# A change to a kernel

A Trainium2 kernel in raw Bass. Each change is traced through the code before it is run; then its result is given, and at the end why.

## The inputs

The reference program's inputs, by name, type and shape:

~~~text
L0_attn_x: float32 [8, 1024, 256]
L0_attn_W_in: float32 [256, 512]
L0_attn_b_in: float32 [512]
L0_attn_conv_w: float32 [256, 1, 4]
L0_attn_conv_b: float32 [256]
L0_attn_W_bc: float32 [256, 32]
L0_attn_b_bc: float32 [32]
L0_attn_W_dt: float32 [256, 256]
L0_attn_b_dt: float32 [256]
L0_attn_A_log: float32 [256, 16]
L0_attn_D: float32 [256]
L0_attn_W_out: float32 [256, 256]
L0_attn_b_out: float32 [256]
L0_attn_ln_g: float32 [256]
L0_attn_ln_b: float32 [256]
L0_ffn_gate_w: float32 [256, 8]
L0_ffn_w1: float32 [8, 256, 512]
L0_ffn_b1: float32 [8, 512]
L0_ffn_ln1_g: float32 [8, 512]
L0_ffn_ln1_b: float32 [8, 512]
L0_ffn_w2: float32 [8, 512, 256]
L0_ffn_b2: float32 [8, 256]
L0_ffn_ln_g: float32 [256]
L0_ffn_ln_b: float32 [256]
~~~

## The kernel

This version passes the check below. Parts that the changes do not touch are left out, as marked.

~~~python
import numpy as np
import concourse.bass as bass
from concourse import mybir
from contextlib import ExitStack, contextmanager
ALU = mybir.AluOpType
ACT = mybir.ActivationFunctionType
AX = mybir.AxisListType
F32 = mybir.dt.float32
BF16 = mybir.dt.bfloat16
I32 = mybir.dt.int32
BATCH, SEQ, DIM, STATE, TAPS = 8, 1024, 256, 16, 4
EXPERTS, HIDDEN = 8, 512
P = 128
EPS = 1e-5
KD = DIM // P
KH = HIDDEN // P
TOKENS = BATCH * SEQ
TILES = TOKENS // P
CHUNK = 512
TPC = CHUNK // P
CHUNKS = TOKENS // CHUNK
PAIRS = STATE // 2
SORTED = 2 * TILES + EXPERTS
LAG = 2
FFN_TURNS = SORTED + LAG
MAMBA_TURNS = CHUNKS * PAIRS
LOADED = FFN_TURNS + 2
GROUP = 8
TURNS = TILES // GROUP
PARTS = 3
BC = 2 * STATE
TASKS = ["ssm0", "ssm1", "gate0", "bc", "dt0", "dt1", "gate1", None]
OUT_TURNS = [3, 4]
CONV_TURN = TASKS.index("ssm1") + 1
DT_TAKEN = TASKS.index("dt1") + 1
CONSTS = 21
class Chain:
    def __init__(self, eng, sem):
        self.eng, self.sem, self.base, self.n = eng, sem, 0, 0
    def mark(self, ins):
        ins.then_inc(self.sem, 1)
        self.n += 1
    def wait(self):
        self.eng.wait_ge(self.sem, self.base + self.n)
    @contextmanager
    def turn(self, i, turns, per_turn):
        base, n = self.base, self.n
        self.base, self.n = base + n + i * per_turn, 0
        yield
        assert self.n == per_turn, (self.n, per_turn)
        self.base, self.n = base, n + turns * per_turn
def build_program(nc, x, W_in, b_in, conv_w, conv_b, W_bc, b_bc, W_dt, b_dt, A_log, D_skip, W_out, b_out,
# ... lines 53 to 55 left out
    xnT_d = nc.dram_tensor("xnT_d", [CHUNKS + 2, P, KD * CHUNK], F32).ap()
    sorted_x = nc.dram_tensor("sorted_x", [LOADED * P, DIM], F32).ap()
    sorted_y = nc.dram_tensor("sorted_y", [FFN_TURNS * P, DIM], F32).ap()
    mamba_d = nc.dram_tensor("mamba_d", [TOKENS + CHUNK, DIM], F32).ap()
    b1_parts_d = nc.dram_tensor("b1_parts_d", [PARTS, EXPERTS * HIDDEN], BF16).ap()
    b2_parts_d = nc.dram_tensor("b2_parts_d", [PARTS, EXPERTS * DIM], BF16).ap()
    ctx = ExitStack()
    with ctx:
        def sb(name, shape, dt=F32):
            return ctx.enter_context(nc.sbuf_tensor(name, shape, dt))
        def pb(name, shape):
            return ctx.enter_context(nc.psum_tensor(name, shape, F32))
        def sem(name):
            return ctx.enter_context(nc.semaphore(name))
# ... lines 70 to 84 left out
        b_bc_sb = sb("b_bc_sb", [PARTS * BC, 1])
        A_sb = sb("A_sb", [P, KD, STATE])
        D_sb = sb("D_sb", [P, KD])
        diagD = sb("diagD", [P, KD, P])
        ident = sb("ident", [P, P])
        before = sb("before", [P, P])
# ... lines 91 to 102 left out
            def __init__(self, tensor, size):
                self.tensor, self.size, self.at = tensor, size, 0
            def take(self, *shape):
                n = int(np.prod(shape))
                v = self.tensor[:, self.at:self.at + n]
                self.at += n
                assert self.at <= self.size, (self.at, self.size)
                if len(shape) == 2:
                    return v.rearrange("p (a b) -> p a b", a=shape[0])
                if len(shape) == 3:
                    return v.rearrange("p (a b c) -> p a b c", a=shape[0], b=shape[1])
                return v
# ... lines 115 to 119 left out
        h_sb = scan_area.take(2, KD, CHUNK)
        hC = scan_area.take(2, KD, CHUNK)
        xT_in = scan_area.take(KD, CHUNK)
        gate_silu = [scan_area.take(KD, CHUNK) for _ in range(2)]
# ... lines 124 to 154 left out
        place_f = early.take(TILES, 2)
        h_last = sb("h_last", [P, KD, STATE])
        xin = sb("xin", [P, DIM])
        ffn_xT = sb("ffn_xT", [P, KD, P])
        h_norm = sb("h_norm", [P, HIDDEN])
        h_T = sb("h_T", [P, KH, P])
# ... lines 161 to 175 left out
        psTr = [psH, psT]
        names = """gate_zero w_small w_mamba w_ffn w_end biases_in b_split b_split_out b_rows_in consts_pool zeros_ready
            zero_fill x_in ve_ready sqrt_ready xn_ready tr_ready T_copied logits_done xT_store0 xT_store1
            scores_ready exp_ready chosen_ready counts_ready placed scattered dve_chain A_exp diag_ready
            xT_loaded ssm_ready gate_ready xpad_free xpad_ready gate_raw gate_done conv_ready xc_ready bc_ready
            bc_taken dt_ready bcp_ready soft_taken soft_exp soft_ready dtx_ready seed_done repB_ready repC_ready
            B_copied exp_done dbx_done scan_done hC_done sum_done y_gated out_ready mo_copied mo_stored
            xin_loaded xin_T xT_copied h_ready bn_done var_ready ve_h rstd_ready norm_done hT_done gelu_done
            y_ready y_copied y_stored pool_consts
            ex_in0 ex_in1 ey_in0 ey_in1 e_chain e_var e_sqrt e_done0 e_done1 e_store0 e_store1""".split()
        S = {n: sem(n) for n in names}
        block = ctx.enter_context(nc.Block())
        def column(v, k):
            return v.rearrange("(k p o) -> k p o", p=P, o=1)[k]
        def everywhere(v):
            return v.rearrange("(a n) -> a n", a=1).to_broadcast([P, v.shape[0]])
# ... lines 192 to 209 left out
        W_SMALL, W_MAMBA = 16 * len(small_loads), 16 * len(mamba_loads)
        W_FFN = 16 * (len(w1_loads) + len(w2_loads) + len(rep_loads))
        @block.sync
        def _(sp):
# ... lines 214 to 230 left out
            for k in range(2):
                sp.dma_start(xnT_d[CHUNKS + k].rearrange("p (n d) -> p n d", d=DIM),
                             y_out[:, :].rearrange("p (a d) -> p a d", a=1).to_broadcast([P, KD * CHUNK // DIM, DIM])
                             ).then_inc(S["zero_fill"], 16)
# ... lines 235 to 247 left out
            def load_tile(t):
                sp.wait_ge(S["xin_T"], t)
                sp.dma_start(xin[:, :], sorted_x[bass.ds(t * P, P), :]).then_inc(S["xin_loaded"], 16)
            def store_tile(u):
                sp.wait_ge(S["y_copied"], u + 1)
                sp.dma_start(sorted_y[bass.ds(u * P, P), :], y_out[:, :]).then_inc(S["y_stored"], 16)
            def load_chunk(g):
                sp.dma_start(xT_in, xnT_d[bass.ds(g, 1)].rearrange("o p (k t) -> p (o k) t", k=KD)).then_inc(S["xT_loaded"], 16)
            def store_mamba(c):
                sp.wait_ge(S["mo_copied"], 2 * c + 2)
                sp.dma_start(mamba_d[bass.ds(c * CHUNK, CHUNK), :].rearrange("(q p) d -> p q d", p=P),
                             mo_stage[:, :].rearrange("p (q d) -> p q d", d=DIM)).then_inc(S["mo_stored"], 16)
# ... lines 260 to 266 left out
            with sp.Fori(0, BATCH) as b:
                for half in range(2):
                    for pr in range(PAIRS):
                        c = b * 2 + half
                        u = c * PAIRS + pr
                        load_tile(u + 2)
# ... lines 273 to 275 left out
                        if pr == TASKS.index("gate1"):
                            sp.wait_ge(S["gate_ready"], 2 * c + 4)
                            load_chunk(c + 2)
            store_mamba(CHUNKS)
            with sp.Fori(MAMBA_TURNS, FFN_TURNS) as u:
                load_tile(u + 2)
                store_tile(u)
            sp.wait_ge(S["xin_loaded"], 16 * LOADED)
            sp.wait_ge(S["xT_loaded"], 16 * (CHUNKS + 2))
            sp.wait_ge(S["mo_stored"], 16 * (CHUNKS + 1) + 16)
            sp.wait_ge(S["exp_done"], CHUNKS * STATE + 2)
            sp.wait_ge(S["dbx_done"], CHUNKS * STATE + 2 + 2)
            for dst, src in end_loads:
                sp.dma_start(dst, src).then_inc(S["w_end"], 16)
            with sp.Fori(0, TILES // 4) as j:
                for q in range(2):
                    t0 = (j * 2 + q) * (2 * P)
                    sp.wait_ge(S[f"e_done{q}"], j + 1)
                    sp.dma_start(ex[q], x[bass.ds(t0, 2 * P), :].rearrange("(n p) d -> p n d", p=P)).then_inc(S[f"ex_in{q}"], 16)
                    sp.dma_start(emo[q], mamba_d[bass.ds(t0 + CHUNK, 2 * P), :].rearrange("(n p) d -> p n d", p=P)).then_inc(S[f"ex_in{q}"], 16)
            sp.wait_ge(S["e_store0"], 16 * TILES // 4 + 16)
            sp.wait_ge(S["e_store1"], 16 * TILES // 4 + 16)
        @block.gpsimd
        def _(pool):
            pool.memset(y_out[:, :], 0.0).then_inc(S["zeros_ready"], 1)
            for k in range(2):
                pool.memset([ident, before][k][:, :], 0.0 if k == 0 else 1.0).then_inc(S["pool_consts"], 1)
            pool.memset(pick[:, :, :], 0.0).then_inc(S["pool_consts"], 1)
            pool.wait_ge(S["pool_consts"], 3)
            pool.affine_select(out=ident[:, :], in_=ident[:, :], compare_op=ALU.not_equal, fill=1.0, base=0,
                               pattern=[[-1, P]], channel_multiplier=1).then_inc(S["pool_consts"], 1)
            pool.affine_select(out=before[:, :], in_=before[:, :], compare_op=ALU.is_gt, fill=0.0, base=0,
                               pattern=[[1, P]], channel_multiplier=-1).then_inc(S["pool_consts"], 1)
            for r in range(PARTS):
                pool.wait_ge(S["pool_consts"], 5 + r)
                pool.affine_select(out=pick[:, :, :], in_=pick[:, :, :], compare_op=ALU.not_equal, fill=1.0,
                                   base=-BC * r, pattern=[[-1, BC], [0, P]], channel_multiplier=1
                                   ).then_inc(S["pool_consts"], 1)
            pool.memset(ones[:, :], 1.0).then_inc(S["pool_consts"], 1)
            pool.memset(ones_bf[:, :], 1.0).then_inc(S["pool_consts"], 1)
            pool.memset(eps_col[:, :], EPS).then_inc(S["pool_consts"], 1)
            pool.memset(half_neg[:, :], -0.5).then_inc(S["pool_consts"], 1)
            pool.memset(h_norm[:, :], 0.0).then_inc(S["pool_consts"], 1)
            pool.memset(h_T[:, :, :], 0.0).then_inc(S["pool_consts"], 1)
            pool.memset(ones_e, 1.0).then_inc(S["pool_consts"], 1)
            pool.memset(not_first, 1.0).then_inc(S["pool_consts"], 1)
            pool.memset(expert_of[:, 0:LAG], 0).then_inc(S["pool_consts"], 1)
            for v, step in ((iota_e[:, :], 1), (iota_tile[:, :], P), (slots, 1)):
                pool.iota(v, pattern=[[step, v.shape[1]]], base=0, channel_multiplier=0,
                          allow_small_or_imprecise_dtypes=True).then_inc(S["pool_consts"], 1)
            pool.wait_ge(S["pool_consts"], CONSTS - 1)
            pool.memset(not_first[:, :, 0:1], 0.0).then_inc(S["pool_consts"], 1)
            pool.wait_ge(S["zero_fill"], 16 * 6)
            pool.wait_ge(S["placed"], 1)
            for i in range(TILES):
                for k in range(2):
                    pool.indirect_dma_start(
                        out=sorted_x, out_offset=bass.IndirectOffsetOnAxis(ap=place[:, i, k:k + 1], axis=0),
                        in_=xn_all[:, i, :], in_offset=None).then_inc(S["scattered"], 16)
            pool.sem_inc(S["dbx_done"], 2)
            pool.memset(gate_silu[1], 0.0).then_inc(S["gate_zero"], 1)
            def inflow_of(s, n, k, g):
                pool.wait_ge(S["B_copied"], s + 1 + 1)
                pool.wait_ge(S["scan_done"], s + 1)
                if n == 0:
                    pool.wait_ge(S["dtx_ready"], g + 1)
                pool.tensor_tensor(inflow[:, k], dtx, B_rep[:, k].rearrange("p (a t) -> p a t", a=1).to_broadcast([P, KD, CHUNK]),
                                   ALU.mult).then_inc(S["dbx_done"], 1)
            def rstd_of(u):
                pool.wait_ge(S["var_ready"], u + 1)
                pool.tensor_tensor(hve[:, :], hmv[:, 1:2], eps_col[:, :], ALU.add).then_inc(S["ve_h"], 1)
                pool.wait_ge(S["ve_h"], u + 1)
                pool.tensor_tensor(hrs[:, :], hve[:, :], half_neg[:, :], ALU.pow).then_inc(S["rstd_ready"], 1)
            for k in range(2):
                inflow_of(k, k, k, 0)
            with pool.Fori(0, BATCH) as b:
                for half in range(2):
                    for pr in range(PAIRS):
                        c = b * 2 + half
                        s = c * STATE + pr * 2
                        inflow_of(s + 2, (pr * 2 + 2) % STATE, 0, c + 1)
                        rstd_of(c * PAIRS + pr)
                        inflow_of(s + 3, (pr * 2 + 3) % STATE, 1, c + 1)
            with pool.Fori(MAMBA_TURNS, FFN_TURNS) as u:
                rstd_of(u)
            pool.wait_ge(S["y_stored"], 16 * FFN_TURNS + 16)
            pool.wait_ge(S["mo_stored"], 16 * (CHUNKS + 1) + 16)
            pool.wait_ge(S["xT_loaded"], 16 * (CHUNKS + 2))
            pool.wait_ge(S["exp_done"], CHUNKS * STATE + 2)
            pool.wait_ge(S["dbx_done"], CHUNKS * STATE + 2 + 2)
            for u in range(TILES // 2):
                if u >= 2:
                    pool.wait_ge(S[f"e_done{u % 2}"], u // 2 + 1)
                for t in range(2):
                    for k, dst in enumerate((ey1, ey2)):
                        pool.indirect_dma_start(
                            out=dst[u % 2][:, t, :], out_offset=None, in_=sorted_y,
                            in_offset=bass.IndirectOffsetOnAxis(ap=place_y[:, 2 * u + t, k:k + 1], axis=0)
                        ).then_inc(S[f"ey_in{u % 2}"], 16)
        @block.scalar
        def _(act):
            act.sem_inc(S["B_copied"], 1)
            for name in ("xT_store0", "xT_store1", "e_store0", "e_store1"):
                act.sem_inc(S[name], 16)
            for dst, src in small_loads:
                act.dma_start(dst, src).then_inc(S["w_small"], 16)
            act.wait_ge(S["pool_consts"], CONSTS)
            with act.Fori(0, TURNS) as j:
                act.wait_ge(S["ve_ready"], j + 1)
                nc.scalar.activation(rstd[:, bass.ds(j * GROUP, GROUP)], mean_var[:, bass.ds(j * GROUP, GROUP), 1],
                                     ACT.Sqrt, bias=eps_col[:, 0:1]).then_inc(S["sqrt_ready"], 1)
                for q in range(GROUP):
                    half, t = q // TPC, q % TPC
                    if t == 0:
                        act.wait_ge(S[f"xT_store{half}"], j * 16 + 16)
                    act.wait_ge(S["tr_ready"], j * GROUP + q + 1 + 1)
                    nc.scalar.activation(stage_T[half][:, :, t, :], psTr[q % 2][:, 0:KD * P].rearrange("p (k t) -> p k t", k=KD),
                                         ACT.Copy).then_inc(S["T_copied"], 1)
                    if t == TPC - 1:
                        act.wait_ge(S["T_copied"], j * GROUP + q + 1)
                        act.dma_start(xnT_d[bass.ds(j * 2 + half, 1)].rearrange("o p n -> p (o n)"),
                                      stage_T[half].rearrange("p k t n -> p (k t n)")).then_inc(S[f"xT_store{half}"], 16)
            act.wait_ge(S["scores_ready"], 1)
            nc.scalar.activation(probs, scratch, ACT.Exp).then_inc(S["exp_ready"], 1)
            act.wait_ge(S["w_small"], W_SMALL)
            nc.scalar.activation(A_sb[:, :, :], A_sb[:, :, :], ACT.Exp).then_inc(S["A_exp"], 1)
            act.wait_ge(S["A_exp"], 1)
            nc.scalar.activation(A_sb[:, :, :], A_sb[:, :, :], ACT.Copy, scale=-1.0).then_inc(S["A_exp"], 1)
            act.wait_ge(S["A_exp"], 2)
            act.sem_inc(S["gelu_done"], 1)
            act.wait_ge(S["gate_zero"], 1)
            act.sem_inc(S["gate_done"], 1)
            def copy_B(s, k):
                act.wait_ge(S["repB_ready"], s + 1)
                act.wait_ge(S["dbx_done"], s + 1)
                nc.scalar.activation(B_rep[:, k], psB[:, :], ACT.Copy).then_inc(S["B_copied"], 1)
            def decay_of(s, n, k, g, par):
                if n == 0:
                    act.wait_ge(S["dtx_ready"], g + 1)
                act.wait_ge(S["scan_done"], s + 1)
                for hd in range(KD):
                    e = nc.scalar.activation(decay[:, k, hd], dt_sb[par][:, hd], ACT.Exp, scale=A_sb[:, hd, n:n + 1])
                e.then_inc(S["exp_done"], 1)
            def copy_xT(t):
                act.wait_ge(S["xin_T"], t + 1)
                nc.scalar.activation(ffn_xT[:, :, :], psX[:, 0:KD * P].rearrange("p (k t) -> p k t", k=KD), ACT.Copy
                                     ).then_inc(S["xT_copied"], 1)
            def copy_y(u):
                act.wait_ge(S["y_ready"], u + 1)
                act.wait_ge(S["y_stored"], u * 16 + 16)
                nc.scalar.activation(y_out[:, :], psX[:, 0:DIM], ACT.Copy).then_inc(S["y_copied"], 1)
            def gelu(u):
                e = act.value_load(expert_of[0:1, bass.ds(u - 1 + LAG, 1)], min_val=0, max_val=EXPERTS - 1)
                act.wait_ge(S["hT_done"], u + 1)
                for k in range(KH):
                    a = nc.scalar.activation(h_T[:, k, :], psT[:, k * P:(k + 1) * P], ACT.Gelu,
                                             scale=g1_T[:, bass.ds(e * KH + k, 1)], bias=be1_T[:, bass.ds(e * KH + k, 1)])
                a.then_inc(S["gelu_done"], 1)
            def take(name, g, par):
                hd = int(name[-1]) if name[-1].isdigit() else 0
                if name[:3] == "ssm":
                    act.wait_ge(S["ssm_ready"], 2 * g + hd + 1)
                    act.wait_ge(S["xpad_free"], g + 1)
                    nc.scalar.activation(xpad[:, hd, TAPS - 1:], psX[:, :], ACT.Identity,
                                         bias=b_in_sb[:, hd:hd + 1]).then_inc(S["xpad_ready"], 1)
                elif name[:4] == "gate":
                    act.wait_ge(S["gate_ready"], 2 * g + hd + 1)
                    nc.scalar.activation(gate_silu[par][:, hd], psX[:, :], ACT.Identity,
                                         bias=b_in_sb[:, KD + hd:KD + hd + 1]).then_inc(S["gate_raw"], 1)
                elif name[:2] == "dt":
                    act.wait_ge(S["dt_ready"], 2 * g + hd + 1)
                    nc.scalar.activation(mid[:, hd], psX[:, :], ACT.Abs, bias=b_dt_sb[:, hd:hd + 1])
                    nc.scalar.activation(dt_sb[par][:, hd], psX[:, :], ACT.Relu, bias=b_dt_sb[:, hd:hd + 1]
                                         ).then_inc(S["soft_taken"], 1)
            def conv_silu(g):
                act.wait_ge(S["conv_ready"], g + 1)
                nc.scalar.activation(x_conv, mid, ACT.Silu).then_inc(S["xc_ready"], 1)
            def gate_silu_of(g, par):
                act.wait_ge(S["gate_raw"], 2 * g + 2)
                nc.scalar.activation(gate_silu[par], gate_silu[par], ACT.Silu).then_inc(S["gate_done"], 1)
            def soft_exp(g):
                act.wait_ge(S["soft_taken"], 2 * g + 2)
                nc.scalar.activation(mid, mid, ACT.Exp, scale=-1.0).then_inc(S["soft_exp"], 1)
            def soft_ln(g):
                act.wait_ge(S["soft_exp"], g + 1)
                nc.scalar.activation(mid, mid, ACT.Ln, bias=1.0).then_inc(S["soft_ready"], 1)
            def copy_mo(c, o):
                act.wait_ge(S["out_ready"], 2 * c + o + 1)
                if o == 0:
                    act.wait_ge(S["mo_stored"], c * 16 + 16)
                nc.scalar.activation(mo_stage[:, o * CHUNK:(o + 1) * CHUNK], psT[:, :], ACT.Copy).then_inc(S["mo_copied"], 1)
            for name in ("ssm0", "ssm1", "gate0", "gate1"):
                take(name, 0, 0)
            conv_silu(0)
            gate_silu_of(0, 0)
            take("dt0", 0, 0)
            take("dt1", 0, 0)
            soft_exp(0)
            soft_ln(0)
            for k in range(2):
                copy_B(k, k)
                decay_of(k, k, k, 0, 0)
            copy_xT(0)
            with act.Fori(0, BATCH) as b:
                for half in range(2):
                    for pr in range(PAIRS):
                        c = b * 2 + half
                        u = c * PAIRS + pr
                        s = c * STATE + pr * 2
                        g, ahead = c + 1, 1 - half
                        state = [(pr * 2 + 2 + k) % STATE for k in range(2)]
                        par = half if pr < PAIRS - 1 else ahead
                        if pr > 0:
                            if TASKS[pr - 1] == "gate0":
                                act.wait_ge(S["y_gated"], g)
                            if TASKS[pr - 1] is not None:
                                take(TASKS[pr - 1], g, ahead)
                            if pr - 1 in OUT_TURNS:
                                copy_mo(c, OUT_TURNS.index(pr - 1))
                        copy_B(s + 2, 0)
                        copy_y(u)
                        decay_of(s + 2, state[0], 0, g, par)
                        copy_xT(u + 1)
                        if pr == DT_TAKEN:
                            soft_exp(g)
                            soft_ln(g)
                        gelu(u)
                        if pr == CONV_TURN:
                            act.wait_ge(S["seed_done"], g + 1)
                            conv_silu(g)
                        if pr == PAIRS - 1:
                            gate_silu_of(g, ahead)
                        copy_B(s + 3, 1)
                        decay_of(s + 3, state[1], 1, g, par)
            for o in range(2):
                copy_mo(CHUNKS, o)
            with act.Fori(MAMBA_TURNS, FFN_TURNS) as u:
                copy_y(u)
                copy_xT(u + 1)
                gelu(u)
            with act.Fori(0, TILES // 4) as j:
                for q in range(2):
                    act.wait_ge(S["e_var"], j * 2 + q + 1)
                    nc.scalar.activation(ers[q], emv[q][:, :, :, 1], ACT.Sqrt, bias=eps_col[:, 0:1]).then_inc(S["e_sqrt"], 1)
                    act.wait_ge(S[f"e_done{q}"], j + 1 + 1)
                    act.dma_start(out[bass.ds((j * 2 + q) * (2 * P), 2 * P), :].rearrange("(n p) d -> p n d", p=P), eo[q]
                                  ).then_inc(S[f"e_store{q}"], 16)
        @block.tensor
        def _(pe):
            for name, ahead in (("tr_ready", 1), ("sum_done", 2)):
                pe.sem_inc(S[name], ahead)
            pe.wait_ge(S["pool_consts"], CONSTS)
            pe.wait_ge(S["w_small"], W_SMALL)
            def logits_of(j, q):
                t = j * GROUP + q
                pe.wait_ge(S["T_copied"], t + 1)
                for k in range(KD):
                    m = nc.tensor.matmul(psX[:, bass.ds(t * EXPERTS, EXPERTS)], stage_T[q // TPC][:, k, q % TPC, :],
                                         gate_sb[:, k, :], start=(k == 0), stop=(k == KD - 1))
                m.then_inc(S["logits_done"], 1)
            with pe.Fori(0, TURNS) as j:
                for q in range(GROUP):
                    pe.wait_ge(S["xn_ready"], j * GROUP + q + 1)
                    if q >= 2:
                        pe.wait_ge(S["T_copied"], j * GROUP + q - 1)
                    for k in range(KD):
                        m = nc.tensor.transpose(psTr[q % 2][:, k * P:(k + 1) * P],
                                                xn_turn[:, q, k * P:(k + 1) * P],
                                                ident[:, :])
                    m.then_inc(S["tr_ready"], 1)
                    if q >= 1:
                        logits_of(j, q - 1)
                logits_of(j, GROUP - 1)
            pe.wait_ge(S["chosen_ready"], 1)
            nc.tensor.matmul(psY[:, 0:CHUNK], before[:, :], scratch.rearrange("p t e -> p (t e)"), start=True, stop=True)
            nc.tensor.matmul(psY[:, CHUNK:], ones[:, :], scratch.rearrange("p t e -> p (t e)"), start=True, stop=True
                             ).then_inc(S["counts_ready"], 1)
            pe.wait_ge(S["w_mamba"], W_MAMBA)
            pe.wait_ge(S["w_ffn"], W_FFN)
            pe.wait_ge(S["b_rows_in"], 32)
            pe.wait_ge(S["diag_ready"], KD)
            def transpose_x(t):
                pe.wait_ge(S["xin_loaded"], 16 * (t + 1))
                for k in range(KD):
                    m = nc.tensor.transpose(psX[:, k * P:(k + 1) * P], xin[:, k * P:(k + 1) * P], ident[:, :])
                m.then_inc(S["xin_T"], 1)
            def transpose_h(u):
                pe.wait_ge(S["norm_done"], u + 1)
                pe.wait_ge(S["gelu_done"], u + 1)
                for k in range(KH):
                    m = nc.tensor.transpose(psT[:, k * P:(k + 1) * P], h_norm[:, k * P:(k + 1) * P], ident[:, :])
                m.then_inc(S["hT_done"], 1)
            def up(t):
                e = pe.value_load(expert_of[0:1, bass.ds(t + LAG, 1)], min_val=0, max_val=EXPERTS - 1)
                pe.wait_ge(S["xT_copied"], t + 1)
                pe.wait_ge(S["norm_done"], t + 1)
                for k in range(KD):
                    nc.tensor.matmul(psH[:, :], ffn_xT[:, k, :], w1_sb[:, bass.ds(e, 1), k, :].rearrange("p o h -> p (o h)"),
                                     start=(k == 0), stop=False)
                nc.tensor.matmul(psH[:, :], ones_bf[:, :], b1_rows[:, bass.ds(e, 1), :].rearrange("p o h -> p (o h)"),
                                 start=False, stop=True).then_inc(S["h_ready"], 1)
            def down(u, taken=None, g=None):
                e = pe.value_load(expert_of[0:1, bass.ds(u, 1)], min_val=0, max_val=EXPERTS - 1)
                if taken is not None:
                    wait_taken(taken, g)
                pe.wait_ge(S["xT_copied"], u + 1)
                pe.wait_ge(S["gelu_done"], u + 1)
                for k in range(KH):
                    nc.tensor.matmul(psX[:, 0:DIM], h_T[:, k, :], w2_sb[:, bass.ds(e, 1), k, :].rearrange("p o d -> p (o d)"),
                                     start=(k == 0), stop=False)
                nc.tensor.matmul(psX[:, 0:DIM], ones_bf[:, :], b2_rows[:, bass.ds(e, 1), :].rearrange("p o d -> p (o d)"),
                                 start=False, stop=True).then_inc(S["y_ready"], 1)
            def spread_B(s, n, par, g):
                if n == 0:
                    pe.wait_ge(S["bcp_ready"], g + 1)
                pe.wait_ge(S["B_copied"], s + 1)
                nc.tensor.matmul(psB[:, :], pick[:, n, :], bc_parts[par], start=True, stop=True).then_inc(S["repB_ready"], 1)
            def spread_C(s, n, k, par):
                pe.wait_ge(S["hC_done"], s + 1)
                nc.tensor.matmul(psC[:, k * CHUNK:(k + 1) * CHUNK], pick[:, n + STATE, :], bc_parts[par],
                                 start=True, stop=True).then_inc(S["repC_ready"], 1)
            def add_up(s, k):
                pe.wait_ge(S["hC_done"], s + 2 + 1)
                for hd in range(KD):
                    m = nc.tensor.matmul(psY[:, hd * CHUNK:(hd + 1) * CHUNK], ident[:, :], hC[:, k, hd],
                                         start=False, stop=True, skip_group_check=True)
                m.then_inc(S["sum_done"], 1)
            def seed():
                for hd in range(KD):
                    m = nc.tensor.matmul(psY[:, hd * CHUNK:(hd + 1) * CHUNK], diagD[:, hd, :], x_conv[:, hd], start=True, stop=True)
                m.then_inc(S["seed_done"], 1)
            def project(dst, weights, src, done):
                for k in range(KD):
                    m = nc.tensor.matmul(dst, weights[k], src[:, k], start=(k == 0), stop=(k == KD - 1))
                m.then_inc(S[done], 1)
            def task(name, g):
                hd = int(name[-1]) if name[-1].isdigit() else 0
                if name[:3] == "ssm":
                    pe.wait_ge(S["xT_loaded"], 16 * (g + 1))
                    project(psX[:, :], [W_in_sb[:, k, hd * P:(hd + 1) * P] for k in range(KD)], xT_in, "ssm_ready")
                elif name[:4] == "gate":
                    project(psX[:, :], [W_in_sb[:, k, DIM + hd * P:DIM + (hd + 1) * P] for k in range(KD)], xT_in, "gate_ready")
                elif name == "bc":
                    pe.wait_ge(S["xc_ready"], g + 1)
                    project(psX[0:PARTS * BC, :], [W_bc_sb[:, k, :, :].rearrange("p r n -> p (r n)") for k in range(KD)],
                            x_conv, "bc_ready")
                elif name[:2] == "dt":
                    project(psX[:, :], [W_dt_sb[:, k, hd * P:(hd + 1) * P] for k in range(KD)], x_conv, "dt_ready")
            def wait_taken(name, g):
                sem_of, count = {"ssm0": ("xpad_ready", 2 * g + 1), "ssm1": ("xpad_ready", 2 * g + 2),
                                 "gate0": ("gate_raw", 2 * g + 1), "gate1": ("gate_raw", 2 * g + 2),
                                 "bc": ("bc_taken", g + 1),
                                 "dt0": ("soft_taken", 2 * g + 1), "dt1": ("soft_taken", 2 * g + 2)}[name]
                pe.wait_ge(S[sem_of], count)
            def out_half(o):
                for q in range(2):
                    for k in range(KD):
                        at = (o * 2 + q) * P
                        m = nc.tensor.matmul(psT[:, q * DIM:(q + 1) * DIM], gated[:, k, at:at + P], W_out_sb[:, k, :],
                                             start=(k == 0), stop=(k == KD - 1))
                m.then_inc(S["out_ready"], 1)
            order = ["ssm0", "ssm1", "gate0", "gate1", "bc", "dt0", "dt1"]
            for at, name in enumerate(order):
                if at:
                    wait_taken(order[at - 1], 0)
                task(name, 0)
            wait_taken("dt1", 0)
            seed()
            for k in range(2):
                spread_B(k, k, 0, 0)
                spread_C(k, k, k, 0)
            transpose_x(0)
            up(0)
            with pe.Fori(0, BATCH) as b:
                for half in range(2):
                    for pr in range(PAIRS):
                        c = b * 2 + half
                        u = c * PAIRS + pr
                        s = c * STATE + pr * 2
                        g, ahead = c + 1, 1 - half
                        state = [(pr * 2 + 2 + k) % STATE for k in range(2)]
                        par = half if pr < PAIRS - 1 else ahead
                        spread_B(s + 2, state[0], par, g)
                        if pr - 1 in OUT_TURNS:
                            pe.wait_ge(S["mo_copied"], 2 * c + OUT_TURNS.index(pr - 1) + 1)
                        transpose_h(u)
                        down(u, TASKS[pr - 1] if pr > 0 else None, g)
                        if pr == 0:
                            pe.wait_ge(S["y_gated"], c + 1)
                            seed()
                        add_up(s, 0)
                        spread_C(s + 2, state[0], 0, par)
                        spread_B(s + 3, state[1], par, g)
                        pe.wait_ge(S["y_copied"], u + 1)
                        transpose_x(u + 1)
                        up(u + 1)
                        if TASKS[pr] is not None:
                            task(TASKS[pr], g)
                        if pr in OUT_TURNS:
                            pe.wait_ge(S["gelu_done"], u + 1 + 1)
                            out_half(OUT_TURNS.index(pr))
                        add_up(s + 1, 1)
                        spread_C(s + 3, state[1], 1, par)
            pe.wait_ge(S["y_gated"], CHUNKS + 1)
            pe.wait_ge(S["gelu_done"], MAMBA_TURNS + 1)
            for o in range(2):
                if o == 1:
                    pe.wait_ge(S["mo_copied"], 2 * CHUNKS + 1)
                out_half(o)
            pe.wait_ge(S["mo_copied"], 2 * CHUNKS + 2)
            with pe.Fori(MAMBA_TURNS, FFN_TURNS) as u:
                transpose_h(u)
                down(u)
                pe.wait_ge(S["y_copied"], u + 1)
                transpose_x(u + 1)
                up(u + 1)
        @block.vector
        def _(dve):
            V = nc.vector
            chain = Chain(dve, S["dve_chain"])
            one = lambda v, shape: v.to_broadcast(shape)
            def hold():
                V.memset(held[:, :], 0.0)
            for name, ahead in (("norm_done", 1), ("scan_done", 2), ("hC_done", 2), ("e_done0", 1), ("e_done1", 1)):
                dve.sem_inc(S[name], ahead)
            dve.wait_ge(S["biases_in"], 32)
            for r in range(PARTS):
                V.tensor_copy(bsplit_bf[:, r, :], bsplit[:, :]).then_inc(S["b_split"], 1)
                dve.wait_ge(S["b_split"], 2 * r + 1)
                if r < PARTS - 1:
                    V.tensor_tensor(bsplit[:, :], bsplit[:, :], bsplit_bf[:, r, :], ALU.subtract).then_inc(S["b_split"], 1)
                    dve.wait_ge(S["b_split"], 2 * r + 2)
            with dve.Fori(0, TURNS) as j:
                with chain.turn(j, TURNS, 2 * GROUP + 1):
                    dve.wait_ge(S["x_in"], 16 * (j + 1) + 16)
                    for q in range(GROUP):
                        chain.mark(V.bn_stats(stats[:, q, :], xn_all[:, bass.ds(j * GROUP + q, 1), :].rearrange("p o d -> p (o d)")))
                    chain.wait()
                    hold()
                    for q in range(GROUP):
                        chain.mark(V.bn_aggr(turn_mv[:, q, :], stats[:, q, :]))
                    chain.wait()
                    V.tensor_copy(mean_var[:, bass.ds(j * GROUP, GROUP), :], turn_mv[:, :, :]).then_inc(S["ve_ready"], 1)
                    dve.wait_ge(S["sqrt_ready"], j + 1)
                    r8 = rstd[:, bass.ds(j * GROUP, GROUP)]
                    chain.mark(V.reciprocal(r8, r8))
                    chain.wait()
                    for q in range(GROUP):
                        t = bass.ds(j * GROUP + q, 1)
                        v = xn_all[:, t, :].rearrange("p o d -> p (o d)")
                        if q == 0:
                            dve.wait_ge(S["tr_ready"], j * GROUP + 1)
                        V.tensor_scalar(xn_turn[:, q, :], v, mean_var[:, t, 0], rstd[:, t], ALU.subtract, ALU.mult
                                        ).then_inc(S["xn_ready"], 1)
                    for q in range(GROUP):
                        t = bass.ds(j * GROUP + q, 1)
                        v = xn_all[:, t, :].rearrange("p o d -> p (o d)")
                        V.tensor_scalar(v, v, mean_var[:, t, 0], rstd[:, t], ALU.subtract, ALU.mult)
            def step(ins):
                chain.mark(ins)
                chain.wait()
# ... lines 737 to 748 left out
            def choose(top, best):
                step(V.tensor_reduce(best[:, :], probs, AX.X, ALU.max))
                step(V.tensor_tensor(scratch, probs, per_tile(best), ALU.is_ge))
                step(V.tensor_scalar(scratch, scratch, -float(EXPERTS), None, ALU.mult))
                step(V.tensor_tensor(scratch, scratch, per_expert(iota_e), ALU.add))
                step(V.tensor_reduce(t3[:, :], scratch, AX.X, ALU.min))
                step(V.tensor_tensor(top, scratch, per_tile(t3), ALU.is_equal))
# ... lines 756 to 798 left out
            prep.base, prep.n = chain.base, chain.n
            def scan_of(s, n, k, half):
                dve.wait_ge(S["exp_done"], s + 1)
                dve.wait_ge(S["dbx_done"], s + 2 + 1)
                for hd in range(KD):
                    start = 0.0 if half == 0 else h_last[:, hd, n:n + 1]
                    a = V.tensor_tensor_scan(h_sb[:, k, hd], decay[:, k, hd], inflow[:, k, hd], start, ALU.mult, ALU.add)
                a.then_inc(S["scan_done"], 1)
            def times_C(s, n, k, half):
                dve.wait_ge(S["scan_done"], s + 2 + 1)
                if half == 0:
                    V.tensor_copy(h_last[:, :, n:n + 1], h_sb[:, k, :, CHUNK - 1:])
                dve.wait_ge(S["repC_ready"], s + 1)
                dve.wait_ge(S["sum_done"], s + 1)
                V.tensor_tensor(hC[:, k], h_sb[:, k], psC[:, k * CHUNK:(k + 1) * CHUNK].rearrange("p (a t) -> p a t", a=1)
                                .to_broadcast([P, KD, CHUNK]), ALU.mult).then_inc(S["hC_done"], 1)
            def hidden_stats(u):
                dve.wait_ge(S["h_ready"], u + 1)
                V.bn_stats(hstats[:, :], psH[:, :]).then_inc(S["bn_done"], 1)
                dve.wait_ge(S["bn_done"], u + 1)
            def hidden_aggregate():
                V.bn_aggr(hmv[:, :], hstats[:, :]).then_inc(S["var_ready"], 1)
            def hidden_norm(u):
                dve.wait_ge(S["rstd_ready"], u + 1)
                dve.wait_ge(S["hT_done"], u + 1)
                V.tensor_scalar(h_norm[:, :], psH[:, :], hmv[:, 0:1], hrs[:, 0:1], ALU.subtract, ALU.mult
                                ).then_inc(S["norm_done"], 1)
            def pad_left(zero):
                if zero:
                    V.memset(xpad[:, :, 0:TAPS - 1], 0.0).then_inc(S["xpad_free"], 1)
                else:
                    V.tensor_copy(xpad[:, :, 0:TAPS - 1], xpad[:, :, CHUNK:]).then_inc(S["xpad_free"], 1)
            def convolve(g, hd):
                dve.wait_ge(S["xpad_ready"], 2 * g + hd + 1)
                for t in range(TAPS):
# ... lines 834 to 841 left out
                    else:
                        prep.mark(a)
            def split_bc(g, par):
                parts = bc_parts[par]
                dve.wait_ge(S["bc_ready"], g + 1)
                V.tensor_scalar(bc_f, psX[0:PARTS * BC, :], b_bc_sb[:, 0:1], None, ALU.add).then_inc(S["bc_taken"], 1)
# ... lines 848 to 855 left out
                V.tensor_tensor(parts[2 * BC:, :], bc_f[2 * BC:, :], bc_mid[2 * BC:, :], ALU.subtract).then_inc(S["bcp_ready"], 1)
            def finish_dt(g, par):
                dve.wait_ge(S["soft_ready"], g + 1)
                prep.mark(V.tensor_tensor(dt_sb[par], dt_sb[par], mid, ALU.add))
                prep.wait()
                dve.wait_ge(S["dbx_done"], g * STATE + 2)
                V.tensor_tensor(dtx, dt_sb[par], x_conv, ALU.mult).then_inc(S["dtx_ready"], 1)
            def gate(c, par):
                dve.wait_ge(S["sum_done"], c * STATE + 2)
                dve.wait_ge(S["gate_done"], c + 1)
                V.tensor_tensor(gated, psY[:, :].rearrange("p (a t) -> p a t", a=KD), gate_silu[par], ALU.mult
                                ).then_inc(S["y_gated"], 1)
            pad_left(True)
# ... lines 869 to 873 left out
            PER_CHUNK = KD * TAPS - 1 + 4 + 1
            with dve.Fori(0, BATCH) as b:
                with prep.turn(b, BATCH, 2 * PER_CHUNK):
                    for half in range(2):
                        for pr in range(PAIRS):
                            c = b * 2 + half
                            u = c * PAIRS + pr
                            s = c * STATE + pr * 2
                            g, ahead = c + 1, 1 - half
                            scan_of(s, pr * 2, 0, half)
                            hidden_stats(u)
                            times_C(s, pr * 2, 0, half)
                            hidden_aggregate()
                            if pr == 0:
                                gate(c, ahead)
                                pad_left(ahead == 0)
                            if pr in (CONV_TURN - 1, CONV_TURN):
                                convolve(g, pr - CONV_TURN + 1)
                            if pr == TASKS.index("bc") + 1:
                                split_bc(g, ahead)
                            if pr == DT_TAKEN + 1:
                                finish_dt(g, ahead)
                            scan_of(s + 1, pr * 2 + 1, 1, half)
                            hidden_norm(u)
                            times_C(s + 1, pr * 2 + 1, 1, half)
            gate(CHUNKS, 1)
            with dve.Fori(MAMBA_TURNS, FFN_TURNS) as u:
                hidden_stats(u)
# ... lines 902 to 908 left out
            PER_PAIR = 16
# ... lines 910 to 953 left out
_INS = ['L0_attn_x', 'L0_attn_W_in', 'L0_attn_b_in', 'L0_attn_conv_w', 'L0_attn_conv_b', 'L0_attn_W_bc', 'L0_attn_b_bc',
# ... lines 955 to 957 left out
def kernel(**inputs):
# ... lines 959 to 964 left out
    for name in _INS:
        a = _np.ascontiguousarray(inputs[name])
        arrays[name] = a
        args.append(nc.dram_tensor(name, a.shape, _mybir.dt.from_np(a.dtype), kind="ExternalInput").ap())
    args.append(nc.dram_tensor("out", (BATCH, SEQ, DIM), F32, kind="ExternalOutput").ap())
# ... lines 970 to 973 left out
~~~

## The check

Each version is built for the chip and then run in the instruction-level simulator with its race detector on. The run must end, and the outputs must be finite and agree with the reference within bounds. A version can fail by a data race, a semaphore race, a deadlock, NaN or inf, wrong values, a read of memory that it has not written, or a refusal by the build. The simulator fills memory that was never written with NaN and refuses most reads of bytes that still belong to an earlier tile.

## Change 1, to the kernel above

~~~diff
--- before.py
+++ after.py
@@ -334,6 +334,7 @@
                         in_=xn_all[:, i, :], in_offset=None).then_inc(S["scattered"], 16)
             pool.sem_inc(S["dbx_done"], 2)
             pool.memset(gate_silu[1], 0.0).then_inc(S["gate_zero"], 1)
+            pool.memset(hC[:, 1], 0.0).then_inc(S["gate_zero"], 1)
             def inflow_of(s, n, k, g):
                 pool.wait_ge(S["B_copied"], s + 1 + 1)
                 pool.wait_ge(S["scan_done"], s + 1)
@@ -403,7 +404,7 @@
             nc.scalar.activation(A_sb[:, :, :], A_sb[:, :, :], ACT.Copy, scale=-1.0).then_inc(S["A_exp"], 1)
             act.wait_ge(S["A_exp"], 2)
             act.sem_inc(S["gelu_done"], 1)
-            act.wait_ge(S["gate_zero"], 1)
+            act.wait_ge(S["gate_zero"], 2)
             act.sem_inc(S["gate_done"], 1)
             def copy_B(s, k):
                 act.wait_ge(S["repB_ready"], s + 1)
@@ -426,6 +427,7 @@
                 nc.scalar.activation(y_out[:, :], psX[:, 0:DIM], ACT.Copy).then_inc(S["y_copied"], 1)
             def gelu(u):
                 e = act.value_load(expert_of[0:1, bass.ds(u - 1 + LAG, 1)], min_val=0, max_val=EXPERTS - 1)
+                act.wait_ge(S["y_ready"], u + 1)
                 act.wait_ge(S["hT_done"], u + 1)
                 for k in range(KH):
                     a = nc.scalar.activation(h_T[:, k, :], psT[:, k * P:(k + 1) * P], ACT.Gelu,
@@ -493,9 +495,6 @@
                             if pr - 1 in OUT_TURNS:
                                 copy_mo(c, OUT_TURNS.index(pr - 1))
                         copy_B(s + 2, 0)
-                        copy_y(u)
-                        decay_of(s + 2, state[0], 0, g, par)
-                        copy_xT(u + 1)
                         if pr == DT_TAKEN:
                             soft_exp(g)
                             soft_ln(g)
@@ -505,7 +504,10 @@
                             conv_silu(g)
                         if pr == PAIRS - 1:
                             gate_silu_of(g, ahead)
+                        copy_y(u)
                         copy_B(s + 3, 1)
+                        copy_xT(u + 1)
+                        decay_of(s + 2, state[0], 0, g, par)
                         decay_of(s + 3, state[1], 1, g, par)
             for o in range(2):
                 copy_mo(CHUNKS, o)
@@ -522,7 +524,7 @@
                                   ).then_inc(S[f"e_store{q}"], 16)
         @block.tensor
         def _(pe):
-            for name, ahead in (("tr_ready", 1), ("sum_done", 2)):
+            for name, ahead in (("tr_ready", 1), ("sum_done", 1)):
                 pe.sem_inc(S[name], ahead)
             pe.wait_ge(S["pool_consts"], CONSTS)
             pe.wait_ge(S["w_small"], W_SMALL)
@@ -641,9 +643,9 @@
                 task(name, 0)
             wait_taken("dt1", 0)
             seed()
-            for k in range(2):
-                spread_B(k, k, 0, 0)
-                spread_C(k, k, k, 0)
+            spread_B(0, 0, 0, 0)
+            spread_C(0, 0, 0, 0)
+            spread_B(1, 1, 0, 0)
             transpose_x(0)
             up(0)
             with pe.Fori(0, BATCH) as b:
@@ -660,12 +662,14 @@
                             pe.wait_ge(S["mo_copied"], 2 * c + OUT_TURNS.index(pr - 1) + 1)
                         transpose_h(u)
                         down(u, TASKS[pr - 1] if pr > 0 else None, g)
+                        add_up(s - 1, 1)
+                        spread_C(s + 1, pr * 2 + 1, 1, half)
+                        spread_B(s + 3, state[1], par, g)
                         if pr == 0:
                             pe.wait_ge(S["y_gated"], c + 1)
                             seed()
                         add_up(s, 0)
                         spread_C(s + 2, state[0], 0, par)
-                        spread_B(s + 3, state[1], par, g)
                         pe.wait_ge(S["y_copied"], u + 1)
                         transpose_x(u + 1)
                         up(u + 1)
@@ -674,8 +678,7 @@
                         if pr in OUT_TURNS:
                             pe.wait_ge(S["gelu_done"], u + 1 + 1)
                             out_half(OUT_TURNS.index(pr))
-                        add_up(s + 1, 1)
-                        spread_C(s + 3, state[1], 1, par)
+            add_up(CHUNKS * STATE - 1, 1)
             pe.wait_ge(S["y_gated"], CHUNKS + 1)
             pe.wait_ge(S["gelu_done"], MAMBA_TURNS + 1)
             for o in range(2):
~~~

### Trace

1. Hunks in order.
- Pool adds a memset of `hC[:, 1]` after `gate_silu[1]`, with a second `gate_zero` increment. ACT waits for `gate_zero` 2.
- `gelu` gains `y_ready >= u + 1` before it writes `h_T`.
- In the ACT loop, `copy_y(u)` moves behind `gelu`, `conv_silu` and `gate_silu_of`. `copy_xT(u + 1)` follows `copy_B(s + 3, 1)`, then both decays.
- PE's head start on `sum_done` drops from 2 to 1.
- The PE prologue drops `spread_C(1, 1, 1, 0)`.
- The PE turn gains `add_up(s - 1, 1)` and `spread_C(s + 1, pr * 2 + 1, 1, half)` after `down`. `spread_B(s + 3)` moves up before the seed.
- The trailing `add_up(s + 1, 1)` and `spread_C(s + 3)` go, and `add_up(CHUNKS * STATE - 1, 1)` follows the loop.

2. Who writes `hC[:, 1]` before the first `add_up(-1, 1)`? Its wait is `hC_done >= -1 + 2 + 1 = 2`, met by DVE's head start alone, so that wait does not order the memset. PE first runs `down(0)`, which waits `xT_copied >= 1`. That comes from `copy_xT(0)`, after ACT's `gate_zero >= 2`. The memset reaches PE through ACT. A Pool memset of SBUF with fp32 is legal, and the values are finite zeros.

3. Does DVE overwrite `hC[:, 1]` too early? `times_C(1)` waits `sum_done >= 2`. The head start is 1 and `add_up(-1)` makes it 2, so the read is finished. `times_C(0)` waits for 1 and writes half 0 only, which nobody has read.

4. Counts of `sum_done`: after `add_up(m)` the value is 1 + (m + 2) = m + 3, as it was with head start 2 and no add for -1. `times_C(s)` needs s + 1, meaning `add_up(s - 2)`. At s = 40 it needs 41 = 38 + 3. `gate(c)` needs 16c + 2, meaning `add_up(16c - 1)`: for c = 1, 18 = 15 + 3. The gate therefore still sees the whole sum of the chunk. Last: loop adds run -1 to 254, the final one is 255, giving 258 = 16 * 16 + 2 for `gate(CHUNKS, 1)`. The final add waits `hC_done >= 258`; DVE gives 2 + 256 = 258.

5. Does `add_up(s - 1, 1)` land in the right sum at `pr == 0`? It precedes `y_gated >= c + 1` and `seed()`, so it joins the old chunk. For c = 0 it adds zeros onto the prologue seed, which is gated with zeroed `gate_silu[1]`. `start=False` after the seed's `start=True` accumulates, since the seed matmul set the bits in each of its two banks. The new seed then clears them and overwrites.

6. `psC` half 1: `spread_C(s + 1)` waits `hC_done >= s + 2`. `times_C(s - 1)` brings it to 2 + s, so the old reader has finished. At s = 0 the value is the head start and half 1 has no earlier reader. `repC_ready`: the prologue gives 1, turn 0 gives 2 and 3. `times_C(1)` needs 2, and a middle turn s = 40 adds 42 and 43 in the order of states 41, 42. The bank of half 0 is separate, so `times_C(s)` reading half 0 does not collide with the write to half 1. The last surplus `spread_C(257)` is gone, and no printed wait asks for that count.

7. Is the operand of `spread_C` the same? Formerly turn pr - 1 used state 2pr + 1 and the next chunk's parity when it was turn 7. Now turn pr uses `pr * 2 + 1` and `half`, the same pair. `split_bc` writes `bc_parts[ahead]` in DVE turn 4; the last PE read of that buffer was in the preceding chunk's turn 7, before the `bc` task whose `bc_ready` DVE waits for.

8. `h_T`: `gelu(u)` no longer follows `copy_y(u)`, which waited for `down(u)`. Is the read by `down` still protected? The new `act.wait_ge(S["y_ready"], u + 1)` closes that, since `y_ready` comes from the last matmul of `down`. The tail loop waits twice for one value, harmlessly.

9. `psX`: `copy_y` runs later, but PE's `pe.wait_ge(S["y_copied"], u + 1)` still stands before `transpose_x`. `take` runs earlier in the ACT turn and `down` waits for it through `wait_taken`. The moved PE matmuls write `psY`, `psC` and `psB`, not `psX`.

10. `psB`: `spread_B(s + 3)` waits `B_copied >= s + 4`. With head start 1, `copy_B(s + 2)` gives s + 4. ACT issues it before `gelu`, independently of this turn's `y_ready`. Then `copy_B(s + 3)` waits `repB_ready >= s + 4`, which `spread_B(s + 3)` supplies before PE stops at `y_copied`.

11. Deadlock, turn 0: PE runs `spread_B(2)` after `copy_B(1)`, `transpose_h(0)`, `down(0)`, `add_up(-1)`, `spread_C(1)`. `spread_B(3)` needs `copy_B(2)`, which ACT has reached. DVE runs `scan_of(0)` with prologue decay and inflow, `times_C(0)`, `gate(0)` with `sum_done` 2. PE seeds, adds 0, spreads 2, waits `y_copied`. ACT does `gelu(0)`, `copy_y(0)`, `copy_B(3)`. PE transposes; `up(1)` needs `norm_done >= 2` and `xT_copied >= 2`. `hidden_norm(0)` needs `rstd_of(0)`; Pool's preceding `inflow_of(2)` needs `B_copied` 4 and `scan_done` 3, both there.

12. Turn 2: `conv_silu(g)` now stands before `copy_y`. Its `conv_ready` comes from `convolve(g, 1)` on DVE after `times_C(s, 0)`; the interior is partly left out. That needs decay, inflow, `up(u)` and `spread_C(s)` of the previous turn plus `take("ssm1")`, earlier in this ACT turn. `seed_done` came in turn 0. No cycle back to `copy_y(u)`.

13. Turns 6 and 7: `soft_exp`/`soft_ln` follow `take("dt1")`. `finish_dt` at DVE turn 7 needs `dbx_done >= 16g + 2`, inflow s + 1 from the previous Pool turn. `decay_of(s + 2)` waits for `dtx_ready`; `decay_of(s + 3)` needs `scan_of(s + 1)`, behind `finish_dt` and fed by previous-turn decay and inflow. Delayed decays are first consumed in the next turn. At turns 3 and 4 `out_half` needs only `gelu(u)`.

14. `hC[:, 1]` may share bytes with early routing buffers; the layout lines are left out. The printed memset stands behind `placed >= 1`, but not behind scatter completion. Whether a live buffer lies there cannot be settled from printed lines, so this remains a residual risk.

15. Forecast: every count re-derives, and each moved access has its wait. The riskiest new access is `add_up(-1, 1)` reading the zeroed half, closed by `gate_zero` 2 through `copy_xT(0)` and `xT_copied`. A pass is expected, with buffer sharing behind the memset the main doubt.

Verdict before the run: it passes the check (chance of passing: 85 in 100).

### Result

The version passed the check.

## Why change 1 passed

A near version failed with a data race:

~~~text
RaceCondition: Single-core race (core 0)
WRITE(h_T) without proper synchronization with prior op READ(h_T) which is PE instruction #288, but this WRITE is only synchronized with PE instructions through #287.
Prior Instruction I-3500 :  PE Matmult out=[dt.float32@psX_set:[[512, 128], [1, 256]]] in=[dt.float32@w2_sb_set:R[PE_tmp_3498][[8192, 128], [1, 256]], dt.float32@h_T_set:[[512, 128], [1, 128]]] start_tensor_calc=True stop_tensor_calc=False tile_size=(128, 128) tile_position=(0, 0) 
[cut]
~~~

From that version to this one:

~~~diff
--- before.py
+++ after.py
@@ -428,4 +428,5 @@
             def gelu(u):
                 e = act.value_load(expert_of[0:1, bass.ds(u - 1 + LAG, 1)], min_val=0, max_val=EXPERTS - 1)
+                act.wait_ge(S["y_ready"], u + 1)
                 act.wait_ge(S["hT_done"], u + 1)
                 for k in range(KH):
~~~

The place most easily broken is the write of `h_T`. In the starting kernel `copy_y(u)` stood before `gelu(u)`, and its `act.wait_ge(S["y_ready"], u + 1)` held ACT until `down(u)` had finished reading `h_T`. Change 1 moves `copy_y(u)` behind `gelu(u)`. The remaining `hT_done` wait covers only `transpose_h(u)`, which PE issues before `down(u)`.

The near version differs by one line, the `y_ready` wait inside `gelu`. Its message names a WRITE of `h_T` against PE #288, synchronized only through #287. Instruction I-3500 reads `w2_sb` and `h_T` with `start_tensor_calc=True`, which is the first matmul of `down`; #287 is likely the last transpose, whose increment feeds `hT_done`. The rule comes from the message: a write must be ordered after every earlier read of the same bytes by another engine. The code supplies the order here, since `y_ready` is incremented by the last matmul of `down`, and the tensor engine skill page states that matmuls complete in program order.

The added wait makes no cycle: `down(u)` needs `gelu_done >= u + 1`, which the head start and the earlier gelus supply. The shifted `sum_done` count also holds: after `add_up(m)` it is m + 3, as before.

The trace in hindsight. The forecast was right, and step 8 decided it, naming both the lost `copy_y` order and the line that replaces it. The counts in steps 4, 6, 10 and 11 recompute.

Step 13 is right that the wait printed directly before `out_half` is met by `gelu(u)`, but it leaves out an earlier wait in PE's turn: in turn 4 PE also waits `mo_copied >= 2c + 1` before `transpose_h`. `copy_mo(c, 0)` supplies it early in the same ACT turn, so no deadlock follows.

Step 12 rested partly on the left-out body of `convolve`. Step 14 left open whether the `hC` memset shares bytes with a live buffer; the pass settles that for the simulator run, not for the chip.

To carry over. When an engine's copy is moved behind a write on the same engine, list the waits that the copy carried and check whether any of them also protected that write from an earlier reader. A wait on an earlier product of the reading engine does not cover reads issued after it.
